# A change to a kernel

A Trainium2 kernel in raw Bass for eight cores. Each change is traced through the code before it is run; then its result is given, and at the end why.

## The inputs

From the reference program:

~~~python
kernel_name = 'mk_decoder_postln_d2_seqx_r8_44b737'
~~~

The reference program's inputs, by name, type and shape, before any split over the cores:

~~~text
x: float32 [32, 64, 256]
ctx_1024: float32 [32, 64, 128]
mask_BxS2_bf1: bool [32, 64]
L0_attn_Wq: float32 [256, 256]
L0_attn_Wk: float32 [16, 256]
L0_attn_Wv: float32 [16, 256]
L0_attn_Wo: float32 [256, 256]
L0_xattn_Wq: float32 [256, 2048]
L0_xattn_Wk: float32 [128, 2048]
L0_xattn_Wv: float32 [128, 2048]
L0_xattn_Wo: float32 [2048, 256]
L0_xattn_gq: float32 [128]
L0_xattn_gk: float32 [128]
L0_ffn_w_gate: int8 [256, 1024]
L0_ffn_w_up: int8 [256, 1024]
L0_ffn_w_down: int8 [1024, 256]
L0_ffn_s_gate: float32 [1024]
L0_ffn_s_up: float32 [1024]
L0_ffn_s_down: float32 [256]
L1_attn_Wq_c: float32 [256, 64]
L1_attn_Wq_up: float32 [64, 2048]
L1_attn_Wk: float32 [256, 128]
L1_attn_Wv: float32 [256, 128]
L1_attn_W_comp: float32 [4096, 128]
L1_attn_q_norm_w: float32 [128]
L1_attn_k_norm_w: float32 [128]
L1_attn_sink: float32 [16]
L1_attn_Wg: float32 [4, 512, 256]
L1_attn_Wo: float32 [1024, 256]
L1_xattn_Wq: float32 [256, 2048]
L1_xattn_Wk: float32 [128, 1024]
L1_xattn_Wv: float32 [128, 1024]
L1_xattn_Wo: float32 [2048, 256]
L1_ffn_wq_gate: int32 [704, 256]
L1_ffn_s_gate: float32 [704]
L1_ffn_wq_up: int32 [704, 256]
L1_ffn_s_up: float32 [704]
L1_ffn_wq_down: int32 [256, 704]
L1_ffn_s_down: float32 [256]
~~~

## The kernel

This version passes the check below. Parts that the changes do not touch are left out, as marked.

~~~python
from contextlib import ExitStack
import concourse.bass as bass
from concourse import mybir
F32 = mybir.dt.float32
BF16 = mybir.dt.bfloat16
F32R = mybir.dt.float32r
I32 = mybir.dt.int32
I8 = mybir.dt.int8
U8 = mybir.dt.uint8
ALU = mybir.AluOpType
ACT = mybir.ActivationFunctionType
AX = mybir.AxisListType
NCORES = 8
P = 128
B, T, D = 32, 64, 256
CB = B // NCORES
CN = CB * T
NT = CN // P
KD = D // P
H, HD = 16, 128
NP = H // 2
NU = H // 4
KV = 8
NB = 4
W1 = T + NB
NEG = -1e30
LN_EPS = 1e-5
FF0 = 1024 // P
FF1_SIZES = [128] * 5 + [64]
FF1N = 704
FF1P = 6 * P
KEY_BANK = {("kt0", 2): 4, ("kt0", 3): 5, ("kt0", 6): 4, ("kt0", 7): 5}
def step_order():
    both = (0, 1)
    turned0, valued0 = (lambda p: [("vt0", p)] if p < NP else []), (lambda p: [("v0", p, j) for j in both])
    early = [("k0", i) for i in range(8)] + turned0(0) + turned0(1)
    for p in range(NP - 1):
        early += valued0(p) + turned0(p + 2)
    early += [("kt0", 0), ("kt0", 1)] + valued0(NP - 1)
    turned1, valued1 = (lambda g: [("vt1", g)]), (lambda g: [("v1", p, j) for p in (2 * g, 2 * g + 1) for j in both])
# ... lines 41 to 52 stand in the diff
        at[name] = (n, b, uses[b])
    return steps, at
STEPS, STEP_AT = step_order()
LAST_V1 = {b: max((n for n in STEPS if n[0] == "v1" and STEP_AT[n][1] == b), key=STEPS.index) for b in (0, 1, 7)}
class Order:
    def __init__(self, eng, sem):
        self.eng, self.sem, self.n = eng, sem, 0
    def count(self, ins):
        ins.then_inc(self.sem, 1)
        self.n += 1
        return self.n
    def then(self, ins):
        self.eng.wait_ge(self.sem, self.count(ins))
def build(nc, a, out):
    ctx = ExitStack()
    step_no = {name: n for name, (n, _, _) in STEP_AT.items()}
    with ctx:
# ... lines 70 to 77 left out
        def view(region, at, *shape):
# ... lines 79 to 81 left out
            v = region[:, at:at + n]
# ... lines 83 to 94 left out
        X = sb("X", [P, NT, D])
# ... lines 96 to 98 left out
        Y = sb("Y", [P, NT, D])
# ... lines 100 to 128 left out
        ps = ctx.enter_context(nc.psum_tensor("ps", [P, 8, 512], F32))
# ... lines 130 to 133 left out
        sd0, sd1, sinkB = view(late, 300, D), view(late, 556, D), view(late, 812, H)
# ... lines 135 to 139 left out
        xk_w, xv_w, xo_w = view(S1, 0, H * HD), view(S1, 2048, H, HD), view(S1, 4096, H, D)
        x1v_w, x1o_w, x1k_w, up_w = view(S1, 0, KV, HD), view(S1, 1024, H, D), view(S1, 5120, KV, HD), view(S1, 6144, NU, 4, P)
        f1_f32, f1_tail = view(S1, 0, 4096), view(S1, 4096, D)
        xq_w = x1q_w = view(S2, 0, KD, H * HD)
        x1q_lo = view(S2r, 0, KD, H * HD)
        VO = S3[:].rearrange("p (q b n) -> p q b n", b=CB, n=D)
        kT0, comp_w, kT1 = view(S4, 0, H, CN), view(S4, 0, 16 * KD, HD), view(S4, 0, KV, CN)
        kraw, qT = view(S5, 0, NT, H, HD), view(S5, 0, H, CN)
        a0q_w, rot0, a0o_w = view(S6, 0, 2 * KD, D), view(S6, 1024, 2, D), view(S6, 1536, KD, D)
        k0T, q0T, v0bd = view(S6, 2048, CN), view(S6, 2304, 2, CN), view(S6, 2816, CB, 32)
        kbd, e0 = view(S6, 2944, CB, 8 * T), view(S6, 4992, 2, 8 * T)
        wg_w, wo_w = view(S6, 0, H, D), view(S6, 4096, 8, D)
        f1d = [view(S6r, 0, 6, D), view(S6r, 6 * D, 6, D)]
        W0 = S7r
        f0g_w, f0u_w, f0d_w = view(W0, 0, KD, 1024), view(W0, 2048, KD, 1024), view(W0, 4096, FF0, D)
        f1g = [view(S7r, 2 * KD * FF1P * s, KD, FF1P) for s in range(2)]
        f1u = [view(S7r, 2 * KD * FF1P * s + KD * FF1P, KD, FF1P) for s in range(2)]
        qcT, keysT, vals = view(S7, 0, CN), view(S7, 256, CB, W1), view(S7, 528, CB, HD)
        l1t1, l1t2, l1k = (view(S7, 1040 + CN * j, CN) for j in range(3))
        rotA, rotB = view(S7, 1808, 2, 2 * CN), view(S7, 2832, 2, 2 * CN)
        keysS = view(S7, 5136, CB, W1)
        x1q_hi = view(S7r, 1040, KD, H * HD)
        ckv, ckt, kwB = view(S7, 3856, HD)[0:16], view(S7, 3984, HD)[0:16], view(S7, 4112, HD)[0:16]
        cq_w, k1_w, v1_w = view(small, 0, KD, 64), view(small, 128, KD, HD), view(small, 384, KD, HD)
        raw0 = view(HL, 0, 1536).bitcast(I32)
        SQ = view(OT, 0, 2, 4, CN)
        SQ1 = OT[:].rearrange("p (s i a m) -> p s i a m", s=2, i=2, a=2)
        silu_b = view(OT, 0, 2, CN)
        OTu = OT[:].rearrange("p (s t h m) -> p s t h m", s=2, t=NT, h=4)
        rrows = [view(VT[:].rearrange("p a b -> p (a b)"), 0, CN)] * 2 + [view(PT, 0, CN)]
        PT0, OT0 = view(PT, 0, 512), view(PT, 512, 2, P)
        PTx = PT[:].rearrange("p (s q t m) -> p s q t m", s=2, q=2, t=NT)
        PTl = PT[:].rearrange("p (q t l m) -> p q t l m", q=2, t=NT, l=2)
        E64 = Eflat[:, 0:2 * 8 * T].rearrange("p (r g k) -> p r g k", r=2, k=T)
        E = Eflat[:].rearrange("p (r g k) -> p r g k", r=2, k=W1)
# ... lines 175 to 184 stand in the diff
                                    "x1q", "f1", "ck", "out"))
        d_xk, d_xo = [sem(f"d_xk{i}") for i in range(2)], [sem(f"d_xo{i}") for i in range(2)]
        v_own, a_own, g_own = sem("v_own"), sem("a_own"), sem("g_own")
        const_v, const_g, const_a = sem("const_v"), sem("const_g"), sem("const_a")
        step_mm, step_free = sem("step_mm"), {b: sem(f"step_free{b}") for b in (0, 1, 3, 4, 5, 7)}
        xt_psum, xt_ready = sem("xt_psum"), sem("xt_ready")
        y_done, y_read, ln_var, ln_log, ln_std, ln_done = (sem(n) for n in ("y_done", "y_read", "ln_var", "ln_log", "ln_std", "ln_done"))
        a0_w, a0_qmm, a0_kmm, a0_vmm, a0_q, a0_k, a0_vbd, a0_kbd = (
            sem("a0_" + n) for n in ("w", "qmm", "kmm", "vmm", "q", "k", "vbd", "kbd"))
        k_sq, k_red, k_ln, k_rs, k_norm = (sem("k_" + n) for n in ("sq", "red", "ln", "rs", "norm"))
        q_sq, q_sum, r_ln, r_row, r_T, r_rq = (sem(n) for n in ("q_sq", "q_sum", "r_ln", "r_row", "r_T", "r_rq"))
        rope_done, plain_done, rot_read = sem("rope_done"), sem("plain_done"), sem("rot_read")
        f0_cvt, f1_cvt, f1_hi, f1_int = (sem(n) for n in ("f0_cvt", "f1_cvt", "f1_hi", "f1_int"))
        q1_whi, q1_wlo, q1_xhi, q1_xlo = (sem("q1_" + n) for n in ("whi", "wlo", "xhi", "xlo"))
        g_mm, g_cp = sem("g_mm"), sem("g_cp")
        f_xhi, f_xlo, f_mm, f_silu, f_hid, f_hhi, f_hlo, f_down = (
            [sem(f"f{i}_{n}") for i in range(2)] for n in ("xhi", "xlo", "mm", "silu", "hid", "hhi", "hlo", "down"))
        (l_qcmm, l_qc, l_kmm, l_kcp, l_ckmm, l_cksum, l_ksq, l_ksum, l_kln, l_krs, l_keys, l_ckss, l_ckln, l_ckrs, l_ckv, l_ckT) = (
# ... lines 203 to 206 left out
        def unit(n, *more):
            U = Unit()
# ... lines 209 to 214 left out
        U4, _ = unit("xa1")
# ... lines 216 to 219 left out
        def bank(i, n=512):
            return ps[:, i, 0:n]
        def step_bank(*step):
            return STEP_AT[step][1]
        def wait_copied(eng, *step):
            _, b, use = STEP_AT[step]
            eng.wait_ge(step_free[b], use)
        Yp = ps[:, 6, :].rearrange("p (t n) -> p t n", n=D)
        block = ctx.enter_context(nc.Block())
        @block.sync
        def _(sp):
            def load(dst, src, s):
                sp.dma_start(dst, src).then_inc(s, 16)
# ... lines 233 to 259 left out
            for b in range(CB):
                sp.dma_start(vals[T:W1, b, :], ckv[NB * b:NB * b + NB, :]).then_inc(d_ck, 16)
            sp.wait_ge(step_mm, step_no["v1", NP - 1, 1] + 1)
            raw1 = f1_f32.bitcast(I32)
            load(raw1, a["f1"], d_f1)
            load(f1_tail[0:64].bitcast(I32), a["f1_tail"], d_f1)
# ... lines 266 to 271 left out
        def _(g):
# ... lines 273 to 278 left out
            for i, rows in ((0, slice(0, 64)), (1, slice(64, P))):
# ... lines 280 to 293 left out
            g.wait_ge(d_f0, 16)
            for c in range(N_F0):
                cut = slice(768 * c, 768 * c + 768)
                g.tensor_copy(W0[:, cut], raw0.bitcast(I8)[:, cut]).then_inc(f0_cvt, 1)
            g.wait_ge(k_rs, 1)
            for i in range(8):
                t, q = i % 2, i // 2
                raw = kraw[:, t, 4 * q:4 * q + 4, :]
                g.tensor_tensor(raw, raw, krs0[:, t, 4 * q:4 * q + 4].unsqueeze(2).broadcast_to([P, 4, HD]),
                                ALU.mult).then_inc(k_norm, 1)
            for c in range(NU):
                cut = slice(512 * c, 512 * c + 512)
                g.wait_ge(q1_whi, c + 1)
                g.tensor_tensor(x1q_lo[:, :, cut], x1q_w[:, :, cut], x1q_hi[:, :, cut].bitcast(F32), ALU.subtract).then_inc(q1_wlo, 1)
# ... lines 308 to 317 stand in the diff
                    g.tensor_tensor(lo, src, hi, ALU.subtract).then_inc(f1_cvt, 1)
            for w in f1g + f1u:
                g.tensor_scalar(w[:, :, FF1N:FF1P], ones[:].rearrange("p (k n) -> p k n", k=KD), 0.0, None, ALU.mult).then_inc(f1_cvt, 1)
        @block.tensor
        def _(pe):
            mm = pe.matmul
            issued = []
            def step(*name):
                n = len(issued)
                assert STEPS[n] == name, (STEPS[n], name)
                issued.append(name)
                _, b, use = STEP_AT[name]
                if use >= 2:
                    pe.wait_ge(step_free[b], use - 1)
# ... lines 332 to 338 left out
            def cross_keys0(i):
# ... lines 340 to 345 left out
                mm(bank(b), ctxT[:, t * P:(t + 1) * P], xk_w[:, q * 512:(q + 1) * 512], start=True, stop=True).then_inc(step_mm, 1)
# ... lines 347 to 358 left out
            def values_out(vo, p, half, o_w, slot, shared):
                b = step(vo, p, half)
                wait_copied(pe, "vt" + vo[1], slot)
                for j in range(2):
                    for l in range(2):
                        s = 2 * half + j
                        x = VT[:, slot % 2, (p % 2 if shared else l) * CN + s * T:(p % 2 if shared else l) * CN + (s + 1) * T]
                        last = mm(ps[64 * l:64 * l + 64, b, j * D:(j + 1) * D], x, o_w[:, 2 * p + l, :], start=True, stop=True,
                                  skip_group_check=True)
                last.then_inc(step_mm, 1)
# ... lines 369 to 373 left out
            def values0(p):
                if p % 4 == 0:
                    pe.wait_ge(d_xo[p // 4], 16)
                for half in range(2):
                    values_out("v0", p, half, xo_w, p, False)
                turned0(p + 2)
            def turned1(gr):
                if gr == 0:
                    pe.wait_ge(d_x1, 16)
                values_turned("vt1", gr, x1v_w)
            def values1_pair(p):
                for half in range(2):
                    values_out("v1", p, half, x1o_w, p // 2, True)
            def keys1(i):
                b = step("k1", i)
                for l in range(2):
                    last = mm(ps[:, b, l * CN:(l + 1) * CN], x1k_w[:, 2 * i + l, :], ctxT, start=True, stop=True, skip_group_check=True)
                last.then_inc(step_mm, 1)
# ... lines 392 to 406 left out
            def turned_sums(u):
                wait_copied(pe, "qr", u)
                wait_copied(pe, "qn", u)
                if u == 0:
                    pe.wait_ge(const_g, 7)
                    pe.wait_ge(y_read, 4)
                for i in range(2):
                    for a in range(2):
                        last = mm(ps[32 * a:32 * a + 32, scale_bank(2), 0:CN], picks[:, i, 3 - u:35 - u], SQ1[:, u % 2, i, a, :],
                                  start=u == 0 and i == 0, stop=u == NU - 1 and i == 1, skip_group_check=True)
                last.then_inc(q_sum, 1)
# ... lines 418 to 423 left out
            def score(U, u, b, w, keys, masked=False):
                if masked:
                    mm(bank(b), identb[:], vmaskb[:].rearrange("p q t l k -> p (q t l k)"), start=True, stop=False, skip_group_check=True)
# ... lines 427 to 446 left out
            def weigh_pairs(U, L, u):
                pe.wait_ge(U.pt_ready, u + 1)
                if u == 0:
                    pe.wait_ge(y_read, L + 1)
                for q in range(2):
                    for t in range(NT):
                        for j in range(2):
                            last = mm(ps[64 * j:64 * j + 64, 6, t * D:(t + 1) * D], PTx[:, u % 2, q, t, j * T:(j + 1) * T],
                                      VO[:, 2 * u + q, 2 * t + j, :], start=u == 0 and q == 0 and t == 0, stop=u == NU - 1 and q == 1,
                                      skip_group_check=True)
                last.then_inc(y_done if u == NU - 1 else U.o_done, 1)
# ... lines 458 to 467 left out
            def score0(u):
# ... lines 469 to 476 left out
                mm(bank(4 + u % 2), identb[:], causalb[:].rearrange("p h k -> p (h k)"), start=True, stop=False, skip_group_check=True)
# ... lines 478 to 556 left out
            weigh_pairs(U1, 1, 0)
            turned1(0)
            turned1(1)
            for u in range(2, NU):
                turn_pairs(U1, u)
                weigh_pairs(U1, 1, u - 1)
            weigh_pairs(U1, 1, NU - 1)
            values1_pair(0)
            values_out("v1", 1, 0, x1o_w, 0, True)
            transposes(2)
            values_out("v1", 1, 1, x1o_w, 0, True)
            def ffn(i, weights):
                L = (2, 5)[i]
# ... lines 570 to 574 left out
                for j in range(nj + 2):
                    if j < nj:
                        if j >= 2:
                            pe.wait_ge(f_hid[i], j - 1)
                        for n, (w, x) in enumerate(gu):
# ... lines 580 to 586 left out
                    if j >= 2:
# ... lines 588 to 591 left out
                        for n, (h, w) in enumerate(downs):
# ... lines 593 to 601 left out
            turned1(2)
            values1_pair(2)
            values_out("v1", 3, 0, x1o_w, 1, True)
            transposes(3)
            values_out("v1", 3, 1, x1o_w, 1, True)
# ... lines 607 to 636 left out
            def values3():
                at = step("va", 0)
                for b in range(CB):
                    for k in range(KD):
                        last = mm(ps[0:64, at, b * P:(b + 1) * P], XT[:, k, b * T:(b + 1) * T], v1_w[:, k, :], start=k == 0, stop=k == 1,
                                  skip_group_check=True)
                last.then_inc(step_mm, 1)
# ... lines 644 to 654 left out
                if u == 1:
                    pe.wait_ge(l_kcp, 1)
                for a in range(2):
                    last = mm(ps[:, qn, a * CN:(a + 1) * CN], up_w[0:64, u, 2 + a, :], qcT[0:64, :], start=True, stop=True, skip_group_check=True)
                last.then_inc(step_mm, 1)
            compressed()
            pe.wait_ge(l_qc, 1)
            pe.wait_ge(d_up, 16)
            rope_pair(0)
            plain(0)
            pe.wait_ge(l_ksq, 1)
            mm(ps[:, 2, 0:CN], ones[:], l1k, start=True, stop=True).then_inc(l_ksum, 1)
            rope_pair(1)
            plain(1)
            turned_sums(0)
# ... lines 670 to 683 stand in the diff
                pe.wait_ge(U3.ot_a, u + 1)
                if u == 0:
                    pe.wait_ge(d_l1o, 16)
                    pe.wait_ge(r_rq, 3)
                    wait_copied(pe, *LAST_V1[7])
                else:
                    pe.wait_ge(g_cp, u)
                for half in range(KD):
                    for h in range(4):
                        last = mm(ps[:, 7, half * CN:(half + 1) * CN], wg_w[:, 4 * u + h, half * P:(half + 1) * P], OTu[:, u % 2, :, h, :],
                                  start=h == 0, stop=h == 3, skip_group_check=True)
                last.then_inc(g_mm, 1)
            def project(u):
                pe.wait_ge(g_cp, u + 1)
                if u == 0:
                    pe.wait_ge(y_read, 4)
                for half in range(KD):
                    for t in range(NT):
# ... lines 702 to 712 stand in the diff
                    for t in range(NT):
                        for l in range(2):
# ... lines 715 to 721 stand in the diff
                pe.wait_ge(U3.pt_ready, u + 1)
# ... lines 723 to 730 stand in the diff
                        last = mm(o, vals[0:W1, 2 * t + j, :], PTl[0:W1, :, t, :, j * T:(j + 1) * T], start=True, stop=True,
                                  skip_group_check=True)
                last.then_inc(U3.v_done, 1)
                if u + 2 < NU:
                    score3(u + 2)
# ... lines 736 to 743 stand in the diff
                for i in (2 * u, 2 * u + 1):
                    wait_copied(pe, "q1", i)
                if u >= 2:
                    pe.wait_ge(U4.s_free, u - 1)
                score(U4, u, 4 + u % 2, T, lambda h, s: kT1[:, h // 2, s * T:(s + 1) * T], masked=True)
            for i in range(NP):
                b = step("q1", i)
                if i == 0:
                    pe.wait_ge(q1_xhi, 1)
                pe.wait_ge(q1_whi, i // 2 + 1)
                pe.wait_ge(q1_wlo, i // 2 + 1)
                for l in range(2):
                    h = 2 * i + l
                    for n, (w, x) in enumerate(((x1q_hi, x_hi), (x1q_lo, x_hi), (x1q_hi, x_lo))):
                        if x is x_lo and h == 0:
                            pe.wait_ge(q1_xlo, 1)
                        for k in range(KD):
                            last = mm(ps[:, b, l * CN:(l + 1) * CN], w[:, k, h * HD:(h + 1) * HD], x[:, k, :], start=n == 0 and k == 0,
                                      stop=n == 2 and k == 1, skip_group_check=True)
                last.then_inc(step_mm, 1)
                if i == 2:
                    score4(0)
                if i == 4:
                    score4(1)
                if i == 6:
                    turn_pairs(U4, 0)
# ... lines 770 to 778 stand in the diff
            transposes(5)
            pe.wait_ge(f1_hi, 4)
            pe.wait_ge(f1_cvt, 12)
            ffn(1, [(f1g[s], f1u[s], f1d[s]) for s in range(2)])
            assert len(issued) == len(STEPS)
        @block.scalar
        def _(act):
            act_ = act.activation
            def step_copy(dst, step):
                n, b, _ = STEP_AT[step]
                act.wait_ge(step_mm, n + 1)
                act_(dst, bank(b), ACT.Copy).then_inc(step_free[b], 1)
            def xt_copy(n):
                act.wait_ge(xt_psum, n)
                act_(XT.rearrange("p k n -> p (k n)"), bank(7), ACT.Copy).then_inc(xt_ready, 1)
# ... lines 794 to 798 left out
            def values_copy(vo, p, half):
                step_copy(VO[:, p, 2 * half:2 * half + 2, :].rearrange("p b n -> p (b n)"), (vo, p, half))
# ... lines 801 to 816 left out
            act_(q0T.rearrange("p a n -> p (a n)"), bank(5), ACT.Copy).then_inc(a0_q, 1)
# ... lines 818 to 823 left out
            for u in range(4):
# ... lines 825 to 827 left out
                act_(PT0, bank(3), ACT.Copy).then_inc(U0.pt_ready, 1)
                for p in (2 * u, 2 * u + 1):
                    if p < NP - 1:
                        values_copy("v0", p, 1)
# ... lines 832 to 840 left out
            def turned_keys(i):
                n, b, _ = STEP_AT["kt0", i]
                act.wait_ge(step_mm, n + 1)
                act_(kT0[:, 2 * i:2 * i + 2, :].rearrange("p h n -> p (h n)"), bank(b), ACT.Copy, scale=gqk_c).then_inc(step_free[b], 1)
# ... lines 845 to 848 left out
            values_copy("v0", NP - 1, 1)
# ... lines 850 to 861 left out
            def turned_pairs(U, u):
# ... lines 863 to 865 left out
                act_(PTx[:, u % 2].rearrange("p q t m -> p (q t m)"), bank(2 + u % 2), ACT.Copy).then_inc(U.pt_ready, 1)
            def turned1(gr):
                step_copy(VT[:, gr % 2, :], ("vt1", gr))
# ... lines 869 to 877 left out
            act_(SQ[:, 1, 2:4, :].rearrange("p h n -> p (h n)"), bank(last_b), ACT.Square).then_inc(q_sq, 1)
# ... lines 879 to 884 left out
            turned1(0)
            turned1(1)
# ... lines 887 to 889 left out
            values_copy("v1", 0, 0)
            ln_rstd(1)
            values_copy("v1", 0, 1)
            def ffn(i, sg, xt_no, L):
# ... lines 894 to 898 left out
                act_(x_hi.rearrange("p k n -> p (k n)"), bank(7), ACT.Copy).then_inc(f_xhi[i], 1)
                if i == 0:
                    values_copy("v1", 1, 1)
                for j in range(nj + 1):
# ... lines 903 to 908 left out
                    if j >= 1:
# ... lines 910 to 913 left out
                        act_(h_hi[0:m, (j - 1) % 2, :], silu_b[0:m, (j - 1) % 2, :], ACT.Copy).then_inc(f_hhi[i], 1)
                act.preload_act_table_set("natural_log_exp_and_others")
            ffn(0, sg0, 2, 2)
            turned1(2)
            values_copy("v1", 2, 0)
            ln_rstd(2)
            values_copy("v1", 2, 1)
            xt_copy(3)
            values_copy("v1", 3, 1)
            act.wait_ge(l_qcmm, 1)
            act_(qcT, ps[:, 2, 0:CN], ACT.Copy).then_inc(l_qc, 1)
            def plain_copy(u):
                n, b, _ = STEP_AT["qn", u]
                act.wait_ge(step_mm, n + 1)
                for q, rows in ((0, slice(64, P)), (1, slice(0, 64))):
                    h = 4 * u + 2 * q
                    act_(qT[rows, h:h + 2, :].rearrange("p h n -> p (h n)"), ps[rows, b, :], ACT.Copy).then_inc(plain_done, 1)
                if u >= 2:
                    act.wait_ge(q_sum, NU + u - 1)
                act_(SQ1[:, u % 2, 1].rearrange("p a m -> p (a m)"), bank(b), ACT.Square).then_inc(step_free[b], 1)
            def turned_squares(u):
                _, b, _ = STEP_AT["qr", u]
                act.wait_ge(rot_read, u + 1)
                act_(SQ1[:, u % 2, 0].rearrange("p a m -> p (a m)"), bank(b), ACT.Square).then_inc(step_free[b], 1)
# ... lines 938 to 943 stand in the diff
            act_(cks[:, 1:2], cks[:, 0:1], ACT.Ln, scale=1.0 / HD, bias=eps6[0:16]).then_inc(l_ckln, 1)
            act.wait_ge(l_ckln, 1)
            act_(cks[:, 2:3], cks[:, 1:2], ACT.Exp, scale=-0.5).then_inc(l_ckrs, 1)
            act.wait_ge(const_v, 3)
            act_(sinkexp8[:], sinkexp8[:], ACT.Exp).then_inc(const_a, 1)
            act.wait_ge(l_ksum, 1)
# ... lines 950 to 965 stand in the diff
                act.wait_ge(U3.tanh, u + 1)
                for q in range(2):
                    for l in range(2):
# ... lines 969 to 991 stand in the diff
                act_(OTu[:, u % 2, 1].rearrange("p h m -> p (h m)"), bank(1), ACT.Copy).then_inc(U3.ot_a, 1)
                if u + 2 < NU:
                    exp3(u + 2)
                if u == 0:
                    act.wait_ge(d_x1q, 16)
                    act.wait_ge(rope_done, NP)
                    act.wait_ge(d_ck, 16 * CB)
                cut = slice(512 * u, 512 * u + 512)
                act_(x1q_hi[:, :, cut], x1q_w[:, :, cut], ACT.Copy).then_inc(q1_whi, 1)
                if u == 2:
                    act.wait_ge(d_f1, 32)
                for c in ((), (), (0, 1), (2, 3))[u]:
                    part = f1_f32[:, 1024 * c:1024 * c + 1024]
# ... lines 1005 to 1033 stand in the diff
        @block.vector
        def _(v):
            order = Order(v, v_own)
            tt, ts_, red = v.tensor_tensor, v.tensor_scalar, v.tensor_reduce
            def layer_norm(L, scale_row=None, beside=None):
                v.wait_ge(y_done, L + 1)
                if scale_row is None:
                    tt(Y[:], Yp, X[:], ALU.add).then_inc(y_read, 1)
                else:
                    tt(Y[:], Yp, scale_row.unsqueeze(1).broadcast_to([P, NT, D]), ALU.mult).then_inc(y_read, 1)
                v.wait_ge(y_read, L + 2)
                if scale_row is not None:
                    order.then(tt(Y[:], Y[:], X[:], ALU.add))
                for t in range(NT):
                    stats = v.bn_stats(bst[:, t, :], Y[:, t, :])
                order.then(stats)
                for t in range(NT):
                    aggregate = v.bn_aggr(mv[:, t, :], bst[:, t, :])
                aggregate.then_inc(ln_var, 1)
                if beside:
                    beside()
                v.wait_ge(ln_std, L + 1)
                for t in range(NT):
                    ts_(X[:, t, :], Y[:, t, :], mv[:, t, 0:1], rstd[:, t:t + 1], ALU.subtract, ALU.mult).then_inc(ln_done, 1)
                v.wait_ge(ln_done, NT * (L + 1))
            def over(x, n):
                return x.unsqueeze(2).broadcast_to([P, 8, n])
            def step_wait(step):
                v.wait_ge(step_mm, step_no[step] + 1)
                return step_bank(*step)
            def values_copy(vo, p, half):
                b = step_wait((vo, p, half))
                v.tensor_copy(VO[:, p, 2 * half:2 * half + 2, :].rearrange("p b n -> p (b n)"), bank(b)).then_inc(step_free[b], 1)
# ... lines 1067 to 1074 left out
            v.tensor_copy(k0T, bank(2, CN)).then_inc(a0_k, 1)
# ... lines 1076 to 1083 left out
            def raw_keys(i):
                t, q = i % 2, i // 2
                b = step_wait(("k0", i))
                v.tensor_copy(kraw[:, t, 4 * q:4 * q + 4, :].rearrange("p h n -> p (h n)"), bank(b)).then_inc(step_free[b], 1)
# ... lines 1088 to 1091 left out
            def front0(u):
                e = e0[:, u % 2, :].rearrange("p (h k) -> p h k", k=T)
                s = bank(4 + u % 2).rearrange("p (h k) -> p h k", k=T)
# ... lines 1095 to 1124 left out
            for f in range(2):
                w = a0q_w[:, KD * f:KD * f + KD, :]
                order.then(tt(w, w, rot0[:, f, :].unsqueeze(1).broadcast_to([P, KD, D]), ALU.mult))
# ... lines 1128 to 1134 left out
            for u in range(4):
                values_copy("v0", 2 * u, 0)
# ... lines 1137 to 1149 left out
                v.tensor_copy(OT0[:, u % 2, :], bank(2, P)).then_inc(U0.ot_v, 1)
                if u < 3:
                    values_copy("v0", 2 * u + 1, 0)
            v.wait_ge(const_v, 2)
            def turned_keys(i):
                b = step_wait(("kt0", i))
                v.tensor_scalar(kT0[:, 2 * i:2 * i + 2, :].rearrange("p h n -> p (h n)"), bank(b), gqk_c, None,
                                ALU.mult).then_inc(step_free[b], 1)
            v.wait_ge(d_x, 16)
            layer_norm(0, beside=lambda: values_copy("v0", NP - 1, 0))
            for i in (3, 5, 6, 7):
                turned_keys(i)
            def softmax_max(U, u, beside=None):
                e, s = E64[:, u % 2], bank(4 + u % 2).rearrange("p (g k) -> p g k", k=T)
# ... lines 1164 to 1167 left out
                if beside:
                    beside()
# ... lines 1170 to 1184 left out
            def query_scales(n):
                units = (slice(0, NU // 2), slice(NU // 2, NU), slice(0, NU))[n]
# ... lines 1187 to 1197 left out
            for i in range(NP - 1):
                b = step_wait(("q0", i))
                v.tensor_copy(qT[:, 2 * i:2 * i + 2, :].rearrange("p h n -> p (h n)"), bank(b)).then_inc(step_free[b], 1)
# ... lines 1201 to 1214 left out
            softmax_max(U1, 3, beside=lambda: query_scales(1)).then_inc(U1.s_free, 1)
# ... lines 1216 to 1219 left out
            layer_norm(1)
            values_copy("v1", 1, 0)
            def ffn(i, su, xt_no):
# ... lines 1223 to 1225 left out
                tt(x_lo.rearrange("p k n -> p (k n)"), bank(7), x_hi.rearrange("p k n -> p (k n)").bitcast(F32),
# ... lines 1227 to 1239 left out
            layer_norm(2, sd0)
            values_copy("v1", 3, 0)
# ... lines 1242 to 1252 left out
            def rotate(u):
                b = step_wait(("qr", u))
                straight = tt(r3(rotA[:, u % 2, :]), r3(bank(b)), cosq, ALU.mult)
                straight.then_inc(rot_read, 1)
                b = step_wait(("qp", u))
                crossed = tt(r3(rotB[:, u % 2, :]), r3(bank(b)), turnq, ALU.mult)
                crossed.then_inc(step_free[b], 1)
                v.wait_ge(rot_read, u + 1)
                wait_copied(v, "qp", u)
                for q, rows in ((0, slice(0, 64)), (1, slice(64, P))):
                    h = 4 * u + 2 * q
                    tt(qT[rows, h:h + 2, :].rearrange("p h n -> p (h n)"), rotA[rows, u % 2, :], rotB[rows, u % 2, :],
                       ALU.add).then_inc(rope_done, 1)
            v.wait_ge(l_ckmm, 1)
            order.then(v.tensor_copy(ckt, ps[0:16, 5, 0:HD]))
            for g in range(1, 4):
                add = tt(ckt, ckt, ps[32 * g:32 * g + 16, 5, 0:HD], ALU.add)
                if g < 3:
# ... lines 1271 to 1280 stand in the diff
                                   op1=ALU.mult).then_inc(l_keys, 1)
            v.wait_ge(l_ckT, 1)
            ts_(keysT[:, :, T:W1], ps[:, 2, CN:CN + 16].rearrange("p (b n) -> p b n", n=NB), qw_c, None, ALU.mult).then_inc(l_keys, 1)
            v.wait_ge(l_keys, 2)
            for lower, upper in ((slice(0, 64), slice(64, P)), (slice(64, P), slice(0, 64))):
# ... lines 1286 to 1291 stand in the diff
                v.wait_ge(U3.v_done, u + 1)
                if u >= 2:
                    v.wait_ge(U3.o_done, u - 1)
                v.tensor_copy(OTu[:, u % 2, 0].rearrange("p h m -> p (h m)"), bank(0)).then_inc(U3.ot_v, 1)
            def front3(u):
                e = E[:, u % 2]
                v.wait_ge(U3.s_done, u + 1)
                if u >= 2:
                    v.wait_ge(U3.t_done, u - 1)
                tt(e.rearrange("p (q g) k -> p q g k", q=2), ps[:, score_bank3(u):score_bank3(u) + 2, 0:4 * W1].rearrange("p q (g k) -> p q g k", k=W1),
                   rq[:, u, :].rearrange("p (q g) -> p q g", q=2).unsqueeze(3).broadcast_to([P, 2, 4, W1]), ALU.mult).then_inc(U3.s_free, 1)
            def compressed3(u):
                e = E[:, u % 2]
                v.wait_ge(U3.s_free, u + 1)
# ... lines 1306 to 1316 left out
                csummed = order.count(red(csum[:], c, AX.X, ALU.add))
                v.wait_ge(v_own, summed)
                added = order.count(tt(sm[:], sm[:], sinkexp8[:, u, :], ALU.add))
                v.wait_ge(v_own, csummed)
                cinverse = order.count(v.reciprocal(cinv[:], csum[:]))
                v.wait_ge(v_own, added)
                inverse = order.count(v.reciprocal(rs[:], sm[:]))
                v.wait_ge(v_own, cinverse)
                tt(e[:, :, T:W1], c[:, :, 0:NB], over(cinv[:], NB), ALU.mult)
                v.wait_ge(v_own, inverse)
                tt(sw, sw, over(rs[:], T), ALU.mult).then_inc(U3.p_ready, 1)
            def group_copy(u):
                v.wait_ge(g_mm, u + 1)
                if u >= 2:
# ... lines 1331 to 1344 stand in the diff
                if u + 1 < NU:
                    back3(u + 1)
                out_copy3(u)
                if u + 2 < NU:
# ... lines 1349 to 1355 stand in the diff
                softmax_max(U4, u).then_inc(U4.s_free, 1)
            for u in range(2):
                softmax_divide(U4, u, masked=True)
            for u in range(2, NU):
                softmax_max(U4, u).then_inc(U4.s_free, 1)
                softmax_divide(U4, u, masked=True)
            layer_norm(4)
            ffn(1, su1, 5)
            layer_norm(5, sd1)
def tables():
    import numpy as np
    f = np.float32
    pos = np.arange(T, dtype=f)
    tok = np.arange(P) % T
# ... lines 1370 to 1373 left out
    part = np.arange(D) % 16
# ... lines 1375 to 1378 left out
    return {
# ... lines 1380 to 1383 left out
        "cos0": np.cos(fr0)[np.arange(D) // 16, part % 4].astype(f),
        "sin0": (np.sin(fr0)[np.arange(D) // 16, part % 4] * sign0).astype(f),
# ... lines 1386 to 1389 left out
def layouts(i):
# ... lines 1391 to 1419 left out
    shared = {
# ... lines 1421 to 1433 left out
        "l1_o": side(folded(g["L1_attn_Wg"].reshape(H * HD, D)), folded(g["L1_attn_Wo"])),
        "x1_q": folded(g["L1_xattn_Wq"]), "x1": side(g["L1_xattn_Wv"], folded(g["L1_xattn_Wo"]), g["L1_xattn_Wk"]),
        "f1": side(folded(g["L1_ffn_wq_gate"].T), folded(g["L1_ffn_wq_up"].T), folded(g["L1_ffn_wq_down"].T[:640])),
        "f1_tail": g["L1_ffn_wq_down"].T[640:],
    }
    a0_kv = side(folded(np.tile(kT[:, straight], (1, 8))), folded(g["L0_attn_Wv"].T))
    x = g["x"].reshape(NCORES, NT, P, D).transpose(0, 2, 1, 3).reshape(NCORES, P, NT * D)
    xT = g["x"].reshape(NCORES, CN, D).transpose(0, 2, 1)
# ... lines 1442 to 1446 left out
def kernel(**inputs):
# ... lines 1448 to 1453 left out
    out = nc.dram_tensor("out", (NT, P, D), F32, kind="ExternalOutput").ap()
    build(nc, aps, out)
    r = run_bass_kernel_spmd(nc, arrays, core_ids=list(range(NCORES)))
    return np.concatenate([r.results[c]["out"].reshape(CB, T, D) for c in range(NCORES)], 0)
~~~

## The check

Each version is built for the chip and then run in the instruction-level simulator with its race detector on. The run must end, and the outputs must be finite and agree with the reference within bounds. A version can fail by a data race, a semaphore race, a deadlock, NaN or inf, wrong values, a read of memory that it has not written, or a refusal by the build. The simulator fills memory that was never written with NaN and refuses most reads of bytes that still belong to an earlier tile.

## Change 1, to the kernel above

~~~diff
--- before.py
+++ after.py
@@ -41,12 +41,12 @@
     late = [("kt0", i) for i in range(2, 8)] + [("q0", i) for i in range(NP)]
     late += turned1(0) + turned1(1) + valued1(0) + turned1(2) + valued1(1)
     rope = [(name, u) for u in range(NU) for name in ("qr", "qp", "qn")]
-    behind = valued1(2)[0:2] + [("va", 0)] + valued1(2)[2:4] + turned1(3) + valued1(3)
+    behind = [("v1", 4, 0), ("va", 0), ("v1", 4, 1), ("v1", 5, 0), ("vt1", 3), ("v1", 5, 1)] + valued1(3)
     rest = [("k1", i) for i in range(4)] + [("q1", i) for i in range(NP)]
     steps, uses, at = early + late + rope + behind + rest, {}, {}
     fixed = dict(KEY_BANK)
     fixed.update(zip(rope, (0, 1, 7, 4, 5, 3, 0, 1, 7, 4, 5, 0)))
-    fixed.update({name: (1, 7, 0)[n % 3] for n, name in enumerate(behind)})
+    fixed.update(zip(behind, (1, 0, 7, 1, 0, 7, 1, 0, 1, 7)))
     for n, name in enumerate(steps):
         b = fixed[name] if name in fixed else (0, 1, 7)[n % 3] if n < len(early) else n % 2
         uses[b] = uses.get(b, 0) + 1
@@ -175,10 +175,10 @@
         ksq = view(S4, 0, 8, 512)
         x_hi, x_lo = (r[:, 0:KD * CN].rearrange("p (k n) -> p k n", k=KD) for r in (HI, LO))
         f1_raw = [f1_f32[:, 1408 * j:1408 * (j + 1)].rearrange("p (k n) -> p k n", n=FF1N) for j in range(2)]
-        f1_parts = ((f1g, f1_raw[0], slice(0, P), (slice(None), slice(0, FF1N))),
-                    (f1u, f1_raw[1], slice(0, P), (slice(None), slice(0, FF1N))),
-                    (f1d, f1_f32[:, 2816:4096].rearrange("p (j n) -> p j n", n=D), slice(0, P), (slice(0, 5), slice(None))),
-                    (f1d, f1_tail[0:64], slice(0, 64), (5, slice(None))))
+        f1_parts = ((f1d, f1_f32[:, 2816:4096].rearrange("p (j n) -> p j n", n=D), slice(0, P), (slice(0, 5), slice(None))),
+                    (f1d, f1_tail[0:64], slice(0, 64), (5, slice(None))),
+                    (f1g, f1_raw[0], slice(0, P), (slice(None), slice(0, FF1N))),
+                    (f1u, f1_raw[1], slice(0, P), (slice(None), slice(0, FF1N))))
         h_hi, h_lo = (r[:, KD * CN:2 * KD * CN].rearrange("p (k n) -> p k n", k=2) for r in (HI, LO))
         (d_x, d_first, d_early, d_a0, d_a0o, d_xv, d_xq, d_const, d_f0, d_l1, d_l1o, d_up, d_comp, d_x1, d_kw, d_x1q, d_f1, d_ck, d_out) = (
             sem("d_" + n) for n in ("x", "first", "early", "a0", "a0o", "xv", "xq", "const", "f0", "l1", "l1o", "up", "comp", "x1", "kw",
@@ -308,10 +308,10 @@
             for n, (w, src, p, at) in enumerate(f1_parts):
                 g.wait_ge(f1_hi, n + 1)
                 lo, hi = w[1][(p,) + at], w[0][(p,) + at].bitcast(F32)
-                if n < 2:
+                if n >= 2:
                     for k in range(KD):
                         g.tensor_tensor(lo[:, k], src[:, k], hi[:, k], ALU.subtract).then_inc(f1_cvt, 1)
-                elif n == 2:
+                elif n == 0:
                     for k in range(0, 5, 2):
                         g.tensor_tensor(lo[:, k:min(k + 2, 5)], src[:, k:min(k + 2, 5)], hi[:, k:min(k + 2, 5)], ALU.subtract).then_inc(f1_cvt, 1)
                 else:
@@ -670,14 +670,16 @@
             rope_pair(2)
             plain(2)
             pe.wait_ge(l_ckv, 1)
+            pe.wait_ge(l_kln, 1)
             pe.transpose(ps[:, 2, CN:CN + 16], ckv, ident[0:16, 0:16]).then_inc(l_ckT, 1)
             turned_sums(1)
             rope_pair(3)
             plain(3)
             turned_sums(2)
-            values1_pair(4)
+            values_out("v1", 4, 0, x1o_w, 2, True)
+            turned_sums(NU - 1)
             score3(0)
-            turned_sums(NU - 1)
+            values3()
             score3(1)
             def group_product(u):
                 pe.wait_ge(U3.ot_v, u + 1)
@@ -702,11 +704,11 @@
                         last = mm(Yp[:, t, :], VT[:, u % 2, half * CN + t * P:half * CN + (t + 1) * P], wo_w[:, KD * u + half, :],
                                   start=u == 0 and half == 0 and t == 0, stop=u == NU - 1 and half == KD - 1, skip_group_check=True)
                 last.then_inc(y_done if u == NU - 1 else U3.o_done, 1)
-            values3()
             query_scales(2)
-            values1_pair(5)
+            values_out("v1", 4, 1, x1o_w, 2, True)
+            values_out("v1", 5, 0, x1o_w, 2, True)
             turned1(3)
-            values_out("v1", 6, 0, x1o_w, 3, True)
+            values_out("v1", 5, 1, x1o_w, 2, True)
             for u in range(NU):
                 pe.wait_ge(U3.p_ready, u + 1)
                 for q in range(2):
@@ -715,7 +717,7 @@
                             last = pe.transpose(ps[0:W1, 4 + q, (t * 2 + l) * P:(t * 2 + l + 1) * P], E[:, u % 2, (q * NT + t) * 2 + l, :], ident)
                 last.then_inc(U3.t_done, 1)
                 if u == 0:
-                    values_out("v1", 6, 1, x1o_w, 3, True)
+                    values1_pair(6)
                     values1_pair(7)
                 if u >= 1:
                     group_product(u - 1)
@@ -723,8 +725,8 @@
                 if u == 0:
                     pe.wait_ge(d_ck, 16 * CB)
                     wait_copied(pe, "va", 0)
-                    for b in range(2):
-                        wait_copied(pe, *LAST_V1[b])
+                    wait_copied(pe, *LAST_V1[0])
+                    wait_copied(pe, *LAST_V1[1])
                 for t in range(NT):
                     for j in range(2):
                         o = bank(t).rearrange("p (q l m) -> p q l m", q=2, l=2)[:, :, :, j * T:(j + 1) * T]
@@ -736,8 +738,9 @@
                 if u >= 1:
                     project(u - 1)
             group_product(NU - 1)
+            keys1(0)
             project(NU - 1)
-            for i in range(4):
+            for i in range(1, 4):
                 keys1(i)
             transposes(4)
             def score4(u):
@@ -770,9 +773,9 @@
                     score4(2)
             for u in range(1, NU):
                 turn_pairs(U4, u)
-                weigh_pairs(U4, 4, u - 1)
                 if u == 1:
                     score4(3)
+                weigh_pairs(U4, 4, u - 1)
             weigh_pairs(U4, 4, NU - 1)
             for _ in range(3):
                 mm(bank(0), ident, VO[:, 0, 0:2, :].rearrange("p b n -> p (b n)"), start=True, stop=True)
@@ -938,6 +941,7 @@
             act.wait_ge(l_kcp, 1)
             act_(l1k, ps[:, 3, 0:CN], ACT.Square).then_inc(l_ksq, 1)
             plain_copy(0)
+            turned_squares(0)
             act.wait_ge(l_cksum, 1)
             act_(ckv, ckt, ACT.Square, accum_out=cks[:, 0:1]).then_inc(l_ckss, 1)
             act.wait_ge(l_ckss, 1)
@@ -950,16 +954,13 @@
             act_(l1k, ps[:, 2, 0:CN], ACT.Ln, scale=1.0 / HD, bias=eps6).then_inc(l_kln, 1)
             act.wait_ge(l_kln, 1)
             act_(l1k, l1k, ACT.Exp, scale=-0.5).then_inc(l_krs, 1)
-            for u in range(NU):
-                if u >= 1:
-                    plain_copy(u)
-                if u == NU - 1:
-                    values_copy("v1", 4, 0)
+            for u in range(1, NU):
+                plain_copy(u)
                 turned_squares(u)
+            values_copy("v1", 4, 0)
             q_scales(2, 1.0, eps6b)
             act.preload_act_table_set("exp_and_others")
-            values_copy("v1", 4, 1)
-            def exp3(u, beside=None):
+            def exp3(u):
                 act.wait_ge(U3.s_free, u + 1)
                 sw = E[:, u % 2, :, 0:T]
                 act_(sw, sw, ACT.Tanh, scale=1.0 / 50.0).then_inc(U3.tanh, 1)
@@ -969,23 +970,21 @@
                         h = 4 * u + 2 * q + l
                         x = E[:, u % 2, 4 * q:4 * q + 4, 0:T].rearrange("p (t l) k -> p l t k", l=2)[:, l]
                         act_(x, x, ACT.Exp, scale=50.0, bias=sinkneg[:, h:h + 1]).then_inc(U3.exp, 1)
-                if beside:
-                    beside()
                 act.wait_ge(U3.cz, u + 1)
                 act_(cb[:, u % 2], cb[:, u % 2], ACT.Exp).then_inc(U3.cexp, 1)
-            def first_values():
-                values_copy("v1", 5, 0)
-                values_copy("v1", 5, 1)
-                turned1(3)
             exp3(0)
-            exp3(1, first_values)
-            values_copy("v1", 6, 0)
-            values_copy("v1", 7, 0)
+            values_copy("v1", 5, 0)
+            turned1(3)
+            exp3(1)
             for u in range(NU):
                 act.wait_ge(U3.t_done, u + 1)
                 if u >= 1:
                     act.wait_ge(U3.v_done, u)
                 act_(PT[0:W1, :].rearrange("p (q m) -> p q m", q=2), ps[0:W1, 4:6, :], ACT.Copy).then_inc(U3.pt_ready, 1)
+                if u == 0:
+                    values_copy("v1", 6, 0)
+                    values_copy("v1", 7, 0)
+                    values_copy("v1", 7, 1)
                 act.wait_ge(U3.v_done, u + 1)
                 if u >= 2:
                     act.wait_ge(U3.o_done, u - 1)
@@ -1005,29 +1004,31 @@
                     act_(part, part.bitcast(I32), ACT.Identity, bias=minus128).then_inc(f1_int, 1)
             act_(f1_tail[0:64], f1_tail[0:64].bitcast(I32), ACT.Identity, bias=minus128[0:64]).then_inc(f1_int, 1)
             act.preload_act_table_set("natural_log_exp_and_others")
-            for k in range(4):
+            for k in (0, 2, 3):
                 step_copy(kT1[:, 2 * k:2 * k + 2, :].rearrange("p h n -> p (h n)"), ("k1", k))
-                if k == 2:
+                if k == 0:
                     ln_rstd(3)
             act.wait_ge(xt_psum, 4)
             act_(x_hi.rearrange("p k n -> p (k n)"), bank(7), ACT.Copy).then_inc(q1_xhi, 1)
+            def ffn1_high(n):
+                if n == 0:
+                    act.wait_ge(f1_int, 5)
+                w, src, p, at = f1_parts[n]
+                act_(w[0][(p,) + at], src, ACT.Copy).then_inc(f1_hi, 1)
             for i in range(NP):
                 step_copy(qT[:, 2 * i:2 * i + 2, :].rearrange("p h n -> p (h n)"), ("q1", i))
+                if i in (1, 2):
+                    ffn1_high(i - 1)
                 if i in (3, 5):
                     exp_pairs(U4, i // 2 - 1)
                 if i == 6:
                     turned_pairs(U4, 0)
-            def ffn1_high(u):
-                if u == 0:
-                    act.wait_ge(f1_int, 5)
-                for w, src, p, at in f1_parts[u:u + 1]:
-                    act_(w[0][(p,) + at], src, ACT.Copy).then_inc(f1_hi, 1)
             for u in range(NU):
                 if u >= 1:
                     turned_pairs(U4, u)
                 if u + 2 < NU:
                     exp_pairs(U4, u + 2)
-                ffn1_high(u)
+                    ffn1_high(u + 2)
             ln_rstd(4)
             ffn(1, sg1, 5, 5)
             ln_rstd(5)
@@ -1271,10 +1272,10 @@
                     order.then(add)
             add.then_inc(l_cksum, 1)
             rotate(0)
+            rotate(1)
             v.wait_ge(l_ckrs, 1)
             v.wait_ge(d_kw, 16)
             v.scalar_tensor_tensor(out=ckv, in0=ckt, scalar=cks[:, 2:3], in1=kwB, op0=ALU.mult, op1=ALU.mult).then_inc(l_ckv, 1)
-            rotate(1)
             v.wait_ge(l_krs, 1)
             v.wait_ge(l_kcp, 1)
             v.scalar_tensor_tensor(out=keysT[:, :, 0:T], in0=r3(l1t1), scalar=qkw_c, in1=r3(l1k), op0=ALU.mult,
@@ -1286,6 +1287,8 @@
                 v.tensor_copy(keysS[lower], keysT[upper]).then_inc(l_keys, 1)
             rotate(2)
             rotate(3)
+            b = step_wait(("va", 0))
+            v.tensor_copy(vals[0:T, :, :].rearrange("p b n -> p (b n)"), ps[0:T, b, :]).then_inc(step_free[b], 1)
             query_scales(2)
             v.wait_ge(const_a, 1)
             def out_copy3(u):
@@ -1331,14 +1334,13 @@
                     v.wait_ge(U3.o_done, u - 1)
                 v.tensor_copy(VT[:, u % 2, :], bank(7)).then_inc(g_cp, 1)
             front3(0)
+            values_copy("v1", 4, 1)
             compressed3(0)
             front3(1)
-            b = step_wait(("va", 0))
-            v.tensor_copy(vals[0:T, :, :].rearrange("p b n -> p (b n)"), ps[0:T, b, :]).then_inc(step_free[b], 1)
             back3(0)
             compressed3(1)
+            values_copy("v1", 5, 1)
             values_copy("v1", 6, 1)
-            values_copy("v1", 7, 1)
             for u in range(NU):
                 if u >= 1:
                     group_copy(u - 1)
@@ -1349,7 +1351,10 @@
                     front3(u + 2)
                     compressed3(u + 2)
             group_copy(NU - 1)
-            layer_norm(3)
+            def second_keys():
+                b = step_wait(("k1", 1))
+                v.tensor_copy(kT1[:, 2:4, :].rearrange("p h n -> p (h n)"), bank(b)).then_inc(step_free[b], 1)
+            layer_norm(3, beside=second_keys)
             v.wait_ge(q1_xhi, 1)
             tt(x_lo.rearrange("p k n -> p (k n)"), bank(7), x_hi.rearrange("p k n -> p (k n)").bitcast(F32), ALU.subtract).then_inc(q1_xlo, 1)
             for u in range(2):
~~~

### Trace

1. Hunks in order.
- `behind` reordered and given banks `(1, 0, 7, 1, 0, 7, 1, 0, 1, 7)`.
- `f1_parts` puts `f1d` and its tail first; the Pool branches follow with `n >= 2` and `n == 0`.
- PE: `wait_ge(l_kln, 1)` before the `ckv` transpose; `v1 4 0`, `turned_sums(3)`, `score3(0)`, `values3()`, `score3(1)`; then `v1 4 1`, `5 0`, `vt1 3`, `5 1`; pairs 6 and 7 inside u = 0.
- PE tail: `keys1(0)` before `project(NU - 1)`; `score4(3)` before `weigh_pairs(U4, 4, 0)`.
- ACT: `turned_squares(0)` early; value copies moved; k1 copies 0, 2, 3; `ffn1_high` at i = 1, 2 and u = 0, 1.
- DVE: `rotate(1)` before `ckv`; `va` copy before `query_scales(2)`; copies of 4 1, 5 1, 6 1; `second_keys` beside `layer_norm(3)`.

2. Does the PE emission match `STEPS`? Emitted after `plain(3)`: (4,0), va, (4,1), (5,0), vt1 3, (5,1), (6,0), (6,1), (7,0), (7,1). The list is the same ten names. Banks: 4,0→1; va→0; 4,1→7; 5,0→1; vt1 3→0; 5,1→7; 6,0→1; 6,1→0; 7,0→1; 7,1→7. `len(early)` is 34, late 25, rope 12, behind 10, so k1 starts at n = 81: banks 1, 0, 1, 0. The assert holds.

3. Does the early rope part cycle? ACT's `turned_squares(0)` waits `rot_read` 1, from DVE `rotate(0)`, which follows `l_cksum` and needs only qr0 and qp0. DVE's `rotate(1)` needs qr1 and qp1, which PE issues after `l_ksq`; ACT's `ACT.Square).then_inc(l_ksq, 1)` stands before `plain_copy(0)`. PE's rope 2 needs banks 0, 1, 7 freed by `turned_squares(0)`, `rotate(0)` and `plain_copy(0)`. PE then waits `l_ckv` (DVE, after `l_ckrs` from ACT) and `l_kln` (ACT, after `l_ksum`, issued earlier by PE). No cycle in the printed lines; `rope_pair`'s body is partly left out and unchanged.

4. The `l_kln` wait: ACT reads `ps[:, 2, 0:CN]` and PE then writes columns from CN of that bank. The Trainium skill's PSUM page says two engines collide per bank and quadrant even at disjoint columns; the wait orders them.

5. Is SQ1 overwritten by the early square? SQ1[:, 0, 0] covers the bytes of `silu_b`. Its readers belong to ffn(0); DVE's `rotate(0)` comes after `layer_norm(2, sd0)`, which waits `y_done` 3, so the hidden products had been consumed. For u = 2, `plain_copy` waits `q_sum` 5, which is `turned_sums(0)`. u = 3 waits 6. Both are reached: PE issues sums 0 and 1 before `rope_pair(3)`.

6. Remaining rope: `plain(3)` on bank 0 waits qr2, freed by ACT after `rot_read` 3; DVE reaches `rotate(2)` after `l_ckT` and `l_keys`, which PE's transpose supplies. `v1 4 0` on bank 1 waits qp2, freed by DVE. `turned_sums(3)` waits ACT on qr3, behind `rotate(3)`, and on qn3, behind `q_sum` 6. ACT's copy of 4 0 comes after its squares, so neither blocks the other.

7. `va` on bank 0 waits qn3, freed in `plain_copy(3)`. DVE waits for it after `rotate(3)`; PE reaches it through `turned_sums(3)` and `score3(0)`. The head of `score3` is left out, but score 0 was issued before the scale product before, so nothing printed ties it to `query_scales(2)`. `vals[0:T]` is S7 528 to 1040: qcT and keysT end at 528, l1t1 starts at 1040, and the earlier tenant W0 was read by ffn(0), finished by `y_done`. The DMA rows T:W1 are other partitions.

8. Value steps against softmax. PE after `query_scales(2)`: 4,1 (bank 7, qn2 freed); 5,0 (bank 1, 4,0 freed by ACT before `q_scales`); vt1 3 (bank 0, va freed by DVE). 5,1 waits 4,1, which DVE copies right after `front3(0)`. Does `front3(0)` need 5,1? It needs `s_done` 1 and `rq`, both earlier. ACT `exp3(0)` waits `cz` 1 from `compressed3(0)`, after the copy of 4,1, already issued. ACT then copies 5,0 and vt1 3, both issued before 5,1. `exp3(1)` waits `s_free` 2 and `cz` 2; DVE runs `front3(1)`, `back3(0)`, `compressed3(1)` with no wait on the later steps.

9. u = 0 on PE: `p_ready` 1, transposes, then 6,0 (bank 1 freed by ACT's 5,0), 6,1 (bank 0 freed by ACT's vt1 3), 7,0 (6,0, copied by ACT after `t_done` 1), 7,1 (5,1, copied by DVE after `compressed3(1)`). All are supplied. Then `wait_copied(pe, *LAST_V1[0])` is 6,1 (DVE) and `LAST_V1[1]` is 7,0 (ACT). `group_product(0)` waits 7,1. Banks 0, 1 and 7 are thus drained before U3 writes them.

10. VT: vt1 3 lands in slot 1, last read by pairs 2 and 3. Slot 0 is next written by `group_copy(0)` behind `g_mm`, after pairs 4 and 5. VO: every DVE copy is covered for PE by a `step_free` wait (4,1 through 5,1; 5,1 through 7,1; 6,1 through `LAST_V1[0]`) before U4 weighs. The f1 load waits `step_no["v1", NP - 1, 1] + 1`, still the last v1.

11. `keys1(0)` writes bank 1, read last by ACT for u = 3. `group_product(3)` just before waits `U3.ot_a` 4 and `ot_v` 4, so banks 0 and 1 are both read. `second_keys` waits k1 1, issued after `project(3)`; `layer_norm(3)` has already waited `y_done` 4. k1 2 needs ACT's copy of k1 0; k1 3 needs DVE's of k1 1. ACT runs `ln_rstd(3)` between, fed by `ln_var`, incremented before `beside()`. No loop closes.

12. Does score4 see DVE's part of kT1? It names no k1 wait. It waits q1 1 on bank 0: that `step_free[0]` value counts k1 1 and k1 3 too, and PE's step for k1 3 already waited on k1 1. Closed by `eng.wait_ge(step_free[b], use)`.

13. f1d early: S6r 0 to 3072 overlies `wg_w`. ACT reaches i = 1 only after `step_mm` of k1 0, which PE issued after `group_product(3)`; the tensor page states that matmuls complete in program order. `wo_w` starts at 4096. f1g and f1u (S7r 0 to 6144) overlie `x1q_hi` (1040 to 5136), but parts 2 and 3 are written only after ACT waited for q1 7. Pool writes their low halves after `f1_hi` 3 and 4. Its counts are 3 + 1 + 2 + 2 + 4 = 12, matching `wait_ge(f1_cvt, 12)`; four `f1_hi` remain.

14. `score4(3)` before weighing waits `s_free` 2, from DVE's max of unit 1, which needs no weighing. Bank 5 is then read. The new DVE copies take PSUM in and SBUF out, which is legal.

15. Forecast: every moved step has its producer ahead of it and every reused bank has a counted release. The riskiest access is DVE's write of kT1 heads 2 and 3, closed by the shared count on `step_free[0]`; next is the early f1d write over `wg_w`, closed by the k1 `step_mm` wait. What remains open is the left-out heads of `score3` and `rope_pair`. A pass is expected.

Verdict before the run: it passes the check (chance of passing: 85 in 100).

### Result

The version passed the check. It also gave the right result on a Trainium2 chip.

## Why change 1 passed

A near version failed with a data race:

~~~text
PsumBankConflict: PSUM bank conflict (core 0): PE WRITE(ps) and the earlier Activation READ(ps) both use PSUM bank 2, partitions 0-31, and nothing orders them: the earlier instruction is Activation instruction #101 and engine PE is only synchronized with Activation instructions through #99.
Prior Instruction I-1887 : ACT Activation wait:S[l_ksum]>=1 out=[dt.float32@S7_set+1552:[[6144, 128], [1, 256]]] in=[dt.float32@ps_set+1024:[[4096, 128], [1, 256]], dt.float32@eps_set+1:[[4, 128], [1, 1]], 0.0078125, 0] func=ActivationFunctionType.Ln  update:S[l_kln]++1
[cut]
~~~

From that version to this one:

~~~diff
--- before.py
+++ after.py
@@ -671,4 +671,5 @@
             plain(2)
             pe.wait_ge(l_ckv, 1)
+            pe.wait_ge(l_kln, 1)
             pe.transpose(ps[:, 2, CN:CN + 16], ckv, ident[0:16, 0:16]).then_inc(l_ckT, 1)
             turned_sums(1)
~~~

The weakest place is PSUM bank 2 around `pe.transpose(ps[:, 2, CN:CN + 16], ...)`. Just before it, ACT's Ln reads `ps[:, 2, 0:CN]`: other columns, same bank and partitions. The Trainium skill's PSUM page states the rule: two engines must not use one bank and quadrant together, even at disjoint columns.

In the old kernel the order was indirect. PE's `turned_sums(0)`, which stands before the transpose, waits through `wait_copied(pe, "qr", u)` for the bank 0 release in `turned_squares(0)`; the step for `qr` 2, on the same bank, waits for that release too. ACT issued that after the Ln, on a strictly FIFO queue. The change moves `turned_squares(0)` ahead of the Ln, so the bank 0 release no longer covers it. `pe.wait_ge(l_ckv, 1)` reaches back only through DVE to `l_ckrs`, an earlier ACT instruction.

The near version lacks only `pe.wait_ge(l_kln, 1)`. Its message names the Ln, I-1887, as Activation #101, with PE synchronized only through #99. That is likely the Exp that raises `l_ckrs`, since the `sinkexp8` Exp stands between the two. The Ln itself increments `l_kln`, so the added wait orders its read before the transpose. The pass on the chip is a run of the version with the wait; no chip run of the near version is shown.

The trace in hindsight. The forecast was right. Step 4 decided it: the Ln reads bank 2, the transpose writes the same bank, and the `l_kln` wait orders them. It did not say that moving `turned_squares(0)` took away the older protection.



Steps 3 and 7 leaned on left-out bodies of `rope_pair` and `score3`, and step 5 on earlier `q_sum` increments that are partly left out. The pass settles step 15's open doubt about those two bodies, for the check.

To carry over. When a PSUM read-and-release is moved earlier on one engine, check which later accesses of other banks were ordered only through that release, comparing bank and quadrant rather than columns, and look for a direct wait on the last reader.
